# A change to a kernel

A Trainium2 kernel in raw Bass. Each change is traced through the code before it is run; then its result is given, and at the end why.

## The inputs

The reference program's inputs, by name, type and shape:

~~~text
x: float32 [16, 512, 128]
adj: float32 [512, 512]
L0_gnn_alpha_train: float32 [512]
L0_gnn_w: float32 [128, 128]
L0_gnn_d: float32 [128]
L0_gnn_fc_in_w: float32 [128, 128]
L0_gnn_fc_in_b: float32 [128]
L1_gnn_W1: float32 [128, 128]
L1_gnn_b1: float32 [128]
L1_gnn_W2: float32 [128, 128]
L1_gnn_b2: float32 [128]
~~~

## The kernel

This version passes the check below. Parts that the changes do not touch are left out, as marked.

~~~python
import numpy as np
import concourse.bass as bass
from concourse import mybir
from contextlib import ExitStack
F32 = mybir.dt.float32
ALU = mybir.AluOpType
ACT = mybir.ActivationFunctionType
AX = mybir.AxisListType
P = 128
N = 512
T = N // P
D = 128
B = 16
C = B * D
STEPS = 8
DT = 1.0 / STEPS
LEAF = 16
LEVELS = [32, 64, 128, 256, 512]
EPS = 2.0 ** -24
LN_EPS = 1e-5
TINY = 1e-34
BIG = 1024.0
CHUNKS = 24
SWEEPS = 4
SMALLEST = 1e-17
CHAIN = 4
UNROLL = 4
NEWTON = 9
INV = 7
# ... lines 30 to 54 left out
class Chain:
    def __init__(self, eng, sem):
        self.eng, self.sem, self.n = eng, sem, 0
    def __call__(self, ins):
        self.post(ins)
        self.sync()
    def post(self, ins):
        ins.then_inc(self.sem, 1)
        self.n += 1
    def sync(self):
        self.eng.wait_ge(self.sem, self.n)
    def restart(self):
        self.sync()
        self.eng.sem_clear(self.sem)
        self.n = 0
def take(eng, sem):
    eng.wait_ge(sem, 1)
    eng.sem_clear(sem)
def wide(ap, n):
    return ap.unsqueeze(2).broadcast_to([ap.shape[0], ap.shape[1], n])
def eig_gnn(nc, x, adj, alpha, w, d, fcw, fcb, W1, b1, W2, b2, consts, out, stop=99):
    ctx = ExitStack()
    with ctx:
        def sb(name, shape):
            return ctx.enter_context(nc.sbuf_tensor(name, shape, F32))
        def sem(name):
            return ctx.enter_context(nc.semaphore(name))
        ps = [ctx.enter_context(nc.psum_tensor(f"ps{i}", [P, N], F32)) for i in range(8)]
        ident = sb("ident", [P, P + 1])
        iota = sb("iota", [P, N])
        step = sb("step", [P, 2 * N])
# ... lines 86 to 91 left out
        before = sb("before", [P, T, N])
# ... lines 93 to 111 left out
        A = sb("A", [P, T, N])
        AsT = sb("AsT", [P, T, N])
        U = sb("U", [P, T, N])
        m1 = sb("m1", [P, T, N])
        m2 = sb("m2", [P, T, N])
        m3 = sb("m3", [P, T, N])
        drow = sb("drow", [P, N])
        erow = sb("erow", [P, N + 2])
        am = sb("am", [P, N + 8])
        qrow = sb("qrow", [P, N])
        small = sb("small", [P, 64])
        NL = N // LEAF
# ... lines 124 to 141 left out
        Vt = sb("Vt", [P, T, N])
        lam = sb("lam", [P, T])
        junk = sb("junk", [P, N])
        junk_a = sb("junk_a", [P, N])
# ... lines 146 to 161 left out
        s_col = sem("s_col")
        s_p = sem("s_p")
        s_row = sem("s_row")
        s_am = sem("s_am")
        s_xn = sem("s_xn")
        s_n2 = sem("s_n2")
        s_nrm = sem("s_nrm")
        s_au = sem("s_au")
        s_tv = sem("s_tv")
# ... lines 171 to 259 left out
        split = ctx.enter_context(nc.sbuf_tensor("split", [P, 4, 2 * T], BF16))
# ... lines 261 to 268 left out
        NPART = 3
        m1w = m1[:, :, :].rearrange("p t n -> p (t n)")
        lnv = sb("lnv", [P, 4, B])
        WG, WN, WNt, WX = (before[:, i, :].rearrange("p (a b) -> p a b", a=T) for i in range(T))
        WXt, WB, WBt, WS1 = (notafter[:, i, :].rearrange("p (a b) -> p a b", a=T) for i in range(T))
        WS2 = junk_a[:, :].rearrange("p (a b) -> p a b", a=T)
        WX1, WX2 = WG[:, :, :].rearrange("p a b -> p (a b)"), WN[:, :, :].rearrange("p a b -> p (a b)")
        feat = [m3[:, 0, :], m3[:, 1, :]]
        hid = [m3[:, 2, :], m3[:, 3, :]]
        def windows(b):
            wl = max(b, P)
            return [(w, wl, range(w // P, (w + wl) // P)) for w in range(0, N, wl)]
        def window(b, j):
            wl = max(b, P)
            w0 = j * P // wl * wl
            return slice(w0, w0 + wl)
        def while_leaves_left(eng, more, ready, sweep, after=None):
            left = eng.alloc_register("leaves_left")
            eng.wait_ge(ready, 1)
            eng.sem_clear(ready)
            with eng.Fori(0, CHUNKS):
                eng.reg_load(left, more[0:1, 0:1].bitcast(mybir.dt.int32))
                with eng.If_ne(left, 0):
                    with eng.Fori(0, SWEEPS):
                        sweep()
                    if after:
                        after()
                    take(eng, ready)
        am2 = Vt[:, :, :].rearrange("p t n -> p (t n)")[:, 0:N + 8]
        XN, AL, N2, NRM, NZ, SG, BETA, DLT, NDL, H2, R2, S, NKAP, NR2, INZ, RN = (small[:, i:i + 1] for i in range(16))
        QN = small[:, 24:25]
        ucol, ucol0, pcol, qc, qc2, uc2, acol, xcol, anext = (c4[:, i, :] for i in (0, 1, 2, 3, 4, 5, 6, 7, 8))
        @block.sync
        def _(sp):
            sp.dma_start(m1[:, :, :], adj.rearrange("(j p) n -> p j n", p=P)).then_inc(ld_adj, 16)
            n = 0
            for dst, name in ((ident[:, :], "c_ident"), (step[:, :], "c_step"), (iota[:, :], "c_iota"),
                              (leafsel[:, :], "c_leaf"), (base4[:, :, :], "c_base"), (own[:, :, :], "c_own"),
                              (sib[:, :, :], "c_sib"), (upper[:, :], "c_upper"), (lower[:, :], "c_lower"),
                              (eye[:, :, :], "c_eye"), (before[:, :, :], "c_before"), (notafter[:, :, :], "c_notafter")):
                src = consts[name]
                if len(dst.shape) == 3:
                    src = src.rearrange("p (a b) -> p a b", a=dst.shape[1])
                sp.dma_start(dst, src).then_inc(ld_c, 16)
            sp.dma_start(al4[:, :], alpha.rearrange("(j p) -> p j", p=P), allow_slow_non_contiguous=True).then_inc(ld_w, 16)
            for dst, src in ((dcol, d), (b1col, b1)):
                sp.dma_start(dst[:, :], src.rearrange("(p o) -> p o", o=1)).then_inc(ld_w, 16)
            for dst, src in ((fcb_r, fcb), (b2_r, b2)):
                sp.dma_start(dst[:, :], src.partition_broadcast(P)).then_inc(ld_w, 16)
            for dst, src in ((wmat, w), (fcw_s, fcw), (W1s, W1), (W2s, W2)):
                sp.dma_start(dst[:, :], src).then_inc(ld_w, 16)
            for j in range(T):
                sp.dma_start(xs[:, j, :].rearrange("p (b d) -> p b d", b=B),
                             x[:, j * P:(j + 1) * P, :].rearrange("b p d -> p b d")).then_inc(ld_x, 16)
            sp.wait_ge(s_adjfree, 2)
            sp.dma_start(m1[:, :, :], consts["c_below"].rearrange("p (a b) -> p a b", a=T)).then_inc(ld_t, 16)
            sp.dma_start(m2[:, :, :], consts["c_next"].rearrange("p (a b) -> p a b", a=T)).then_inc(ld_t, 16)
            if stop <= 2:
                sp.wait_ge(s_tri, 1)
                return
            sp.wait_ge(s_leaf, 1)
            sp.wait_ge(s_vz, 1)
            sp.wait_ge(s_zdone, 1)
            per = P // LEAF
            for b in range(NL):
                p0 = (b % per) * LEAF
                sp.dma_start(Vt[p0:p0 + LEAF, b // per, b * LEAF:(b + 1) * LEAF], Zq[b:b + 1, :, :]).then_inc(s_v, 16)
            for j in range(T):
                sp.dma_start(lam[:, j:j + 1], lamq[j * per:(j + 1) * per, :]).then_inc(s_v, 16)
            if stop <= 3:
                sp.wait_ge(s_v, 16 * (NL + T))
                return
            if stop <= 4:
                sp.wait_ge(s_vn, len(LEVELS))
                return
            for m in range(T):
                sp.wait_ge(s_y, m + 1)
                sp.dma_start(out[:, m * P:(m + 1) * P, :].rearrange("b p d -> p b d"),
                             xs[:, m, :].rearrange("p (b d) -> p b d", b=B)).then_inc(s_out, 16)
            sp.wait_ge(s_out, 16 * T)
        @block.tensor
        def _(pe):
# ... lines 351 to 358 left out
            for m in range(T):
# ... lines 360 to 362 left out
                last.then_inc(s_at, 1)
            def spread(bank, column, t=0):
                for j in range(t, T):
                    last = nc.tensor.transpose(bank[:, j * P:(j + 1) * P], column[:, j:j + 1].broadcast_to([P, P]),
                                               ident[:, 0:P])
                return last
            def spread_column(t):
                take(pe, s_col)
                spread(ps[0], acol, t).then_inc(s_row, 1)
            def spread_product(t):
                take(pe, s_p)
                spread(ps[1], pcol, t).then_inc(s_au, 1)
            pe.wait_ge(s_dg, 1)
            spread(ps[0], c4[:, 10, :]).then_inc(s_dr, 1)
# ... lines 377 to 417 left out
            pe.wait_ge(s_xe0, 2 * B)
            def euler(grp, piece):
                m, i = piece // 4, piece % 4
                if piece == 0:
# ... lines 422 to 449 left out
            def count_left():
                take(pe, s_left)
                nc.tensor.matmul(ps[0][0:1, 0:1], qs[:, 8:9], ones[0:NL, 0:1], start=True, stop=True).then_inc(s_leftp, 1)
# ... lines 453 to 596 left out
        def _(pool):
            if stop <= 2:
                return
            z = Chain(pool, s_z)
            ts, tt = nc.gpsimd.tensor_scalar, nc.gpsimd.tensor_tensor
            nc.gpsimd.memset(zt[:, :, :], 0.0).then_inc(s_rotd, 1)
            def sweep():
                take(pool, s_rot)
                for i in range(LEAF - 2, -1, -1):
                    sn, cs = rots[:, i, 0:1], rots[:, i, 1:2]
                    z.post(ts(zt[:, 0, :], Zq[:, i + 1, :], cs, None, ALU.mult))
                    z.post(ts(zt[:, 1, :], Zq[:, i, :], sn, None, ALU.mult))
                    z.post(ts(zt[:, 2, :], Zq[:, i, :], cs, None, ALU.mult))
                    z(ts(zt[:, 3, :], Zq[:, i + 1, :], sn, None, ALU.mult))
                    z.post(tt(Zq[:, i + 1, :], zt[:, 0, :], zt[:, 1, :], ALU.add))
                    z(tt(Zq[:, i, :], zt[:, 2, :], zt[:, 3, :], ALU.subtract))
                z.restart()
                nc.gpsimd.tensor_copy(zt[:, 0, 0:1], zt[:, 1, 0:1]).then_inc(s_rotd, 1)
            while_leaves_left(pool, more_g, s_moreg, sweep)
            nc.gpsimd.tensor_copy(zt[:, 2, 0:1], zt[:, 3, 0:1]).then_inc(s_zdone, 1)
        @block.scalar
        def _(act):
            def layernorm_scalar(done):
                for j in range(T):
                    act.wait_ge(s_lnc, done + j + 1)
                    nc.scalar.activation(m1w[:, :], hT[:, j * C:(j + 1) * C] if done else h[:, j, :],
                                         ACT.Square).then_inc(s_lnq, 1)
                    act.wait_ge(s_lnv, done + j + 1)
                    nc.scalar.activation(lnv[:, 1, :], lnv[:, 0, :], ACT.Sqrt).then_inc(s_lns, 1)
            act.wait_ge(s_dsq, 1)
            nc.scalar.activation(c4[:, 9, :], c4[:, 8, :], ACT.Sqrt).then_inc(s_sq, 1)
            def householder(t, odd):
                row_k = (am, am2)[odd]
                take(act, s_am)
                nc.scalar.activation(junk_a[:, t * P:N], row_k[:, t * P:N], ACT.Square, accum_out=XN).then_inc(s_xn, 1)
                take(act, s_n2)
                nc.scalar.activation(NRM, N2, ACT.Sqrt).then_inc(s_nrm, 1)
            act.wait_ge(ld_w, 16 * 9)
            nc.scalar.activation(c4[:, 13, :], al4[:, :], ACT.Exp, scale=-1.0).then_inc(s_exp, 1)
            act.wait_ge(s_ast, 1)
            for m in range(T):
                last = nc.scalar.activation(AsT[:, m, :], ps[1 + m][:, :], ACT.Copy)
            last.then_inc(s_at2, 1)
            for n in range(2 * B):
                b = n % B
                if n == 2 * B - 1:
                    nc.scalar.activation(junk_a[:, 0:1], ones[:, 0:1], ACT.Copy).then_inc(s_et, 1)
                act.wait_ge(s_xt0, n + 1)
                nc.scalar.activation(hT[:, b * N:(b + 1) * N], ps[2 + b % 4][:, :], ACT.Copy).then_inc(s_xe0, 1)
            def store_state(grp, piece):
                if piece % 4 == 3:
                    take(act, s_tb)
                    b = ((grp - 1) % 4) * 4 + piece // 4
                    nc.scalar.activation(hT[:, b * N:(b + 1) * N], ps[6 + (piece // 4) % 2][:, :],
                                         ACT.Copy).then_inc(s_et, 1)
                if piece == 15:
                    take(act, s_mb)
                    for m in range(T):
                        last = nc.scalar.activation(h[:, m, grp * N:(grp + 1) * N], ps[2 + m][:, :], ACT.Copy)
                    last.then_inc(s_eh, 1)
            for t in range(T):
                with act.Fori(0, 2):
                    for grp in range(4):
                        for piece in range(16):
                            householder(t, piece % 2)
                            store_state(grp, piece)
            layernorm_scalar(0)
            if stop <= 2:
                return
            def sweep():
                take(act, s_q1)
                nc.scalar.activation(qs[:, 1:2], qs[:, 0:1], ACT.Sqrt).then_inc(s_q1r, 1)
                for i in range(LEAF - 2, -1, -1):
                    take(act, s_qr)
                    nc.scalar.activation(qr[:, 1, i:i + 1], qr[:, 0, i:i + 1], ACT.Sqrt).then_inc(s_qrr, 1)
                    if i == LEAF - 8:
                        take(act, s_q2)
                        nc.scalar.activation(qs[:, 3:4], qs[:, 2:3], ACT.Sqrt).then_inc(s_q2r, 1)
            while_leaves_left(act, more_a, s_morea, sweep)
            if stop <= 3:
                return
            for li, b in enumerate(LEVELS):
                act.wait_ge(s_zzq, li + 1)
                nc.scalar.activation(rows[9][:, 1:N + 1], rows[4][:, 1:N + 1], ACT.Sqrt).then_inc(s_tau, 1)
                act.wait_ge(s_btp, li + 1)
                for i in range(T):
                    win = window(b, i)
                    last = nc.scalar.activation(m3[:, i, win], ps[i][:, win], ACT.Copy)
                last.then_inc(s_bt, 1)
                act.wait_ge(s_xq, li + 1)
# ... lines 687 to 693 left out
                for j in range(T):
                    win = window(b, j)
                    last = nc.scalar.activation(Vt[:, j, win], ps[j][:, win], ACT.Copy)
                last.then_inc(s_vn, 1)
            if stop <= 4:
# ... lines 699 to 719 left out
        def _(dve):
# ... lines 721 to 736 left out
            c(nc.vector.tensor_scalar(pos, deg, 0.0, None, ALU.is_gt))
            nc.vector.tensor_scalar(dmx, deg, TINY, None, ALU.max).then_inc(s_dsq, 1)
            dve.wait_ge(s_sq, 1)
            c(nc.vector.reciprocal(dis, dsq))
# ... lines 741 to 766 left out
            dve.wait_ge(s_as, 1)
            nc.vector.tensor_copy(junk[:, 0:1], ones[:, 0:1]).then_inc(s_adjfree, 2)
            dve.wait_ge(ld_w, 16 * 9)
            c(nc.vector.tensor_scalar(dcol[:, :], dcol[:, :], 0.0, 1.0, ALU.max, ALU.min))
            dve.wait_ge(s_wt, 1)
            c.post(nc.vector.tensor_copy(wT[:, :], ps[6][:, 0:P]))
# ... lines 773 to 786 left out
                                                 op0=ALU.mult, op1=ALU.add))
            for n in range(B):
                j, grp = n % T, n // T
                dve.wait_ge(s_h0, n + 1)
                nc.vector.tensor_tensor(h[:, j, grp * N:(grp + 1) * N].rearrange("p (b d) -> p b d", b=4),
                                        ps[2 + n % 4][:, :].rearrange("p (b d) -> p b d", b=4),
                                        fcb_r[:, :].unsqueeze(1).broadcast_to([P, 4, D]), ALU.add).then_inc(s_he0, 1)
            nc.vector.tensor_copy(junk[:, 0:1], ones[:, 0:1]).then_inc(s_eh, 1)
            dve.wait_ge(ld_t, 32)
            h_ = Chain(dve, s_tv)
            stt, ts, tt = nc.vector.scalar_tensor_tensor, nc.vector.tensor_scalar, nc.vector.tensor_tensor
            column = lambda tab, t, k: tab[:, t:T, bass.ds(k, 1)].rearrange("p j o -> p (j o)")
            def householder(t, kk, odd, last=False):
                c0 = P * t
                k = c0 + kk
                nk = k if last else k + 1
                u_row, u_before = ((am, am2), (am2, am))[odd]
                w = slice(c0, N)
                on = slice(t, T)
                def update_q(j):
                    h_.post(stt(out=A[:, j, w], in0=qrow[:, w], scalar=uc2[:, j:j + 1], in1=A[:, j, w],
                                op0=ALU.mult, op1=ALU.add))
                def update_u(j):
                    if j < T:
                        h_.post(stt(out=A[:, j, w], in0=u_before[:, w], scalar=qc2[:, j:j + 1], in1=A[:, j, w],
                                    op0=ALU.mult, op1=ALU.add))
                def product(j):
                    if j < T:
                        h_.post(stt(out=m3[:, j, w], in0=A[:, j, w], scalar=1.0, in1=u_row[:, w],
                                    op0=ALU.mult, op1=ALU.mult, accum_out=xcol[:, j:j + 1]))
                for j in range(t, T):
                    update_q(j)
                take(dve, s_row)
                tt(u_row[:, w], ps[0][:, w], step[:, bass.ds(N - 2 - kk, N - c0)], ALU.mult).then_inc(s_am, 1)
                h_.post(nc.vector.tensor_copy(drow[:, bass.ds(k, 1)], ps[0][:, bass.ds(k, 1)]))
                h_.post(nc.vector.tensor_copy(AL, ps[0][:, bass.ds(nk, 1)]))
                h_(tt(ucol0[:, on], acol[:, on], column(m1, t, k), ALU.mult))
                update_u(t)
                h_.post(ts(SG, AL, 0.0, -1.0, ALU.is_ge, ALU.mult))
                update_u(t + 1)
                take(dve, s_xn)
                h_(stt(out=H2, in0=AL, scalar=AL, in1=XN, op0=ALU.mult, op1=ALU.add))
                ts(N2, H2, TINY, None, ALU.max).then_inc(s_n2, 1)
                update_u(t + 2)
                update_u(t + 3)
                h_.post(ts(NZ, XN, 0.0, None, ALU.is_gt))
                h_(ts(INZ, XN, 0.0, None, ALU.is_equal))
                product(t)
                take(dve, s_nrm)
                h_(nc.vector.reciprocal(RN, NRM))
                product(t + 1)
                h_(stt(out=RN, in0=RN, scalar=N2, in1=NRM, op0=ALU.mult, op1=ALU.add))
                product(t + 2)
                h_(stt(out=BETA, in0=SG, scalar=0.5, in1=RN, op0=ALU.add, op1=ALU.mult))
                product(t + 3)
                h_(stt(out=DLT, in0=BETA, scalar=AL, in1=NZ, op0=ALU.subtract, op1=ALU.mult))
                h_(ts(NDL, DLT, -1.0, None, ALU.mult))
                stt(out=pcol[:, on], in0=column(A, t, nk), scalar=NDL, in1=xcol[:, on],
                    op0=ALU.mult, op1=ALU.add).then_inc(s_p, 1)
                h_.post(nc.vector.tensor_copy(u_row[:, bass.ds(k + 1, 1)], NDL))
                h_.post(stt(out=H2, in0=DLT, scalar=DLT, in1=XN, op0=ALU.mult, op1=ALU.add))
                h_.post(stt(out=ucol[:, on], in0=column(m2, t, k), scalar=NDL, in1=ucol0[:, on],
                            op0=ALU.mult, op1=ALU.add))
                h_(tt(erow[:, bass.ds(k, 1)], AL, DLT, ALU.add))
                h_.post(nc.vector.tensor_copy(column(U, t, k), ucol[:, on]))
                h_(tt(H2, H2, INZ, ALU.add))
                h_(nc.vector.reciprocal(R2, H2))
                h_(ts(NR2, R2, -2.0, None, ALU.mult))
                h_.post(ts(uc2[:, on], ucol[:, on], NR2, None, ALU.mult))
                take(dve, s_au)
                h_(stt(out=junk[:, w], in0=ps[1][:, w], scalar=1.0, in1=u_row[:, w],
                       op0=ALU.mult, op1=ALU.mult, accum_out=S))
                h_(ts(NKAP, S, R2, -1.0, ALU.mult, ALU.mult))
                h_.post(stt(out=qc[:, on], in0=ucol[:, on], scalar=NKAP, in1=pcol[:, on], op0=ALU.mult, op1=ALU.add))
                if last:
                    h_.restart()
                    return
                h_(stt(out=QN, in0=NDL, scalar=NKAP, in1=ps[1][:, bass.ds(k + 1, 1)], op0=ALU.mult, op1=ALU.add))
                h_.post(ts(qc2[:, on], qc[:, on], NR2, None, ALU.mult))
                h_(stt(out=anext[:, on], in0=uc2[:, on], scalar=QN, in1=column(A, t, k + 1), op0=ALU.mult, op1=ALU.add))
                stt(out=acol[:, on], in0=qc2[:, on], scalar=NDL, in1=anext[:, on],
                    op0=ALU.mult, op1=ALU.add).then_inc(s_col, 1)
                h_(stt(out=qrow[:, w], in0=u_row[:, w], scalar=NKAP, in1=ps[1][:, w], op0=ALU.mult, op1=ALU.add))
            for blank in (qrow[:, :], am2, uc2, qc2, acol):
                h_.post(nc.vector.memset(blank, 0.0))
            h_(nc.vector.tensor_copy(anext, column(A, 0, 0)))
            h_.restart()
            nc.vector.tensor_copy(acol, anext).then_inc(s_col, 1)
            for t in range(T):
                with dve.Fori(0, P if t < T - 1 else P - UNROLL, UNROLL) as kk:
                    for n in range(UNROLL):
                        householder(t, kk + n, n % 2)
                    h_.restart()
            for n in range(UNROLL):
                householder(T - 1, P - UNROLL + n, n % 2, n == UNROLL - 1)
            h_(nc.vector.memset(erow[:, N - 1:N + 2], 0.0))
            nc.vector.tensor_copy(junk[:, 0:1], ones[:, 0:1]).then_inc(s_tri, 1)
            if stop <= 2:
                return
            ln = Chain(dve, s_ln)
            per_batch = lambda ap: ap.rearrange("p (b d) -> p b d", b=B)
            def layernorm(j, done, a, b, centred, result):
                mean, var, sd = lnv[:, 2, :], lnv[:, 0, :], lnv[:, 1, :]
                if b is not None:
                    ln(nc.vector.tensor_tensor(centred, a, b, ALU.add))
                ln(nc.vector.tensor_reduce(mean, per_batch(centred), AX.X, ALU.add))
                ln(nc.vector.tensor_scalar(mean, mean, 1.0 / D, None, ALU.mult))
# ... lines 894 to 899 left out
                dve.wait_ge(s_lns, done + j + 1)
                ln(nc.vector.reciprocal(lnv[:, 3, :], sd))
                return nc.vector.tensor_tensor(per_batch(result), per_batch(centred), wide(lnv[:, 3, :], D), ALU.mult)
            dve.wait_ge(s_eh, 1)
            for j in range(T):
                ln(layernorm(j, 0, xs[:, j, :], h[:, j, :], h[:, j, :], xs[:, j, :]))
            q = Chain(dve, s_q)
            def magnitude(out, x):
                return nc.vector.scalar_tensor_tensor(out=out, in0=x, scalar=-1.0, in1=x, op0=ALU.mult, op1=ALU.max)
            U32 = mybir.dt.uint32
            R = NL
            nc.vector.memset(Vt[:, :, :], 0.0).then_inc(s_vz, 1)
            ae, dleaf, eleaf = m3[:, 0, :], m3[:, 1, :], m3[:, 2, :]
            q(magnitude(ae, erow[:, 0:N]))
            q.post(nc.vector.tensor_copy(dleaf, drow[:, :]))
            q(nc.vector.tensor_copy(eleaf, erow[:, 0:N]))
            q.post(nc.vector.memset(eleaf[:, LEAF - 1::LEAF], 0.0))
            q(nc.vector.tensor_tensor(dleaf[:, LEAF - 1:N - LEAF:LEAF], dleaf[:, LEAF - 1:N - LEAF:LEAF],
# ... lines 918 to 928 left out
            LEFT, REV, FWD, RF = S1(8), S1(9), S1(10), S1(11)
# ... lines 930 to 932 left out
            D_, E_ = Dq[:, 0:LEAF], Eq[:, 0:LEAF]
# ... lines 934 to 944 left out
            W_ = lambda i: qw[:, i, :]
# ... lines 946 to 948 left out
            V_ = lambda i: qr[:, i, 0:LEAF]
            at = lambda tab, i: qr[:, tab, i:i + 1]
            X, ROOT, RI, U_, NSG, MAG, TT, FF, PP, GT, BM, GG, EM, SE, INJ, ER = range(16)
# ... lines 952 to 965 left out
            def picked(acc, arr, onehot, scratch):
                q.post(stt(out=scratch, in0=arr, scalar=1.0, in1=onehot, op0=ALU.mult, op1=ALU.mult, accum_out=acc))
# ... lines 968 to 972 left out
            def two_by_two(n):
# ... lines 974 to 999 left out
                elif n == 6:
                    ts(S1(2), HN, TINY, None, ALU.max).then_inc(s_q2, 1)
                    q.post(tt(RZ, RZ, RT1, ALU.add))
                    q.post(ts(SC, CS, 0.0, 2.0, ALU.is_ge, ALU.mult))
# ... lines 1004 to 1038 left out
            def rotation(i):
# ... lines 1040 to 1056 left out
                SIN, COS = qraw[:, i, 0:1], qraw[:, i, 1:2]
# ... lines 1058 to 1070 left out
            def sweep():
# ... lines 1072 to 1097 left out
                q(tt(SG1, DIF, EL, ALU.mult))
                ts(S1(0), S1(0), TINY, None, ALU.max).then_inc(s_q1, 1)
                q.post(ts(SG1, SG1, 0.0, 2.0, ALU.is_ge, ALU.mult))
                q.post(ts(SG2, SG2, -1.0, None, ALU.add))
# ... lines 1102 to 1139 left out
            def count_left():
                nc.vector.tensor_copy(S1(62), S1(61)).then_inc(s_left, 1)
                take(dve, s_leftp)
                nc.vector.tensor_copy(more_a[:, :], ps[0][0:1, 0:1]).then_inc(s_morea, 1)
                nc.vector.tensor_copy(more_g[:, :], ps[0][0:1, 0:1]).then_inc(s_moreg, 1)
                nc.vector.tensor_copy(more_p[:, :], ps[0][0:1, 0:1]).then_inc(s_morep, 1)
                nc.vector.tensor_copy(more_d[:, :], ps[0][0:1, 0:1]).then_inc(s_mored, 1)
# ... lines 1147 to 1151 left out
            L = lambda i: lanes[:, i, :]
# ... lines 1153 to 1156 left out
            def own_value(dst, src):
                for j in range(T):
                    g.post(stt(out=junk[:, j * P:(j + 1) * P], in0=src[:, j * P:(j + 1) * P], scalar=1.0,
                               in1=ident[:, 0:P], op0=ALU.mult, op1=ALU.mult, accum_out=dst[:, j:j + 1]))
                g.sync()
            sg, ae2, u = qrow, am[:, 0:N], U_row
            ORG = small[:, 20:21]
            OWN, LOWOWN, OWNPEN = own_m[:, 0, :], own_m[:, 1, :], own_m[:, 2, :]
# ... lines 1165 to 1177 left out
            for li, b in enumerate(LEVELS):
# ... lines 1179 to 1192 left out
                g.sync()
                nc.vector.tensor_copy(small[:, 23:24], small[:, 22:23]).then_inc(s_z1, 1)
                dve.wait_ge(s_zr, li + 1)
                bl, bz, tol, tol2 = blk(0), blk(1), blk(2), blk(3)
# ... lines 1197 to 1240 left out
                g(ts(split[:, 3, 0:T], key4, BIG / 2, None, ALU.is_ge))
                nc.vector.tensor_copy(small[:, 23:24], small[:, 22:23]).then_inc(s_par, 1)
                dve.wait_ge(s_sr, li + 1)
                zs, ds, z2, zz, w, fl, cc, pv, tau = (row(i) for i in (0, 1, 2, 4, 5, 6, 7, 8, 9))
# ... lines 1245 to 1257 left out
                for n in range(CHAIN + 1):
# ... lines 1259 to 1276 left out
                    g(tt(fl, t1, pv, ALU.mult))
                nc.vector.tensor_copy(small[:, 23:24], small[:, 22:23]).then_inc(s_zzq, 1)
                dve.wait_ge(s_tau, li + 1)
                zsig, nss = row(5), row(8)
# ... lines 1281 to 1292 left out
                for r in range(T):
# ... lines 1294 to 1299 left out
                    g(tt(m2[:, r, most], m2[:, r, most], prod[:, most], ALU.subtract))
                nc.vector.tensor_copy(small[:, 23:24], small[:, 22:23]).then_inc(s_bm, 1)
                dall = row(12)
                g.post(tt(t1, after_of(7), after_of(7), ALU.mult))
# ... lines 1304 to 1309 left out
                g(tt(t1, t1, after_of(6), ALU.mult))
                g.post(tt(dall, t1, dp, ALU.add))
                g(tt(kp, kp, t2, ALU.mult))
                zf2, pen, dpen = row(2), row(3), row(4)
                g(tt(zsig, zsig, kp, ALU.mult))
                g.post(ts(pen, kp, -BIG, BIG, ALU.mult, ALU.add))
                if b < P:
                    tiles = lambda r: r.rearrange("p (q t) -> p q t", t=P)
                    over = lambda m: m.unsqueeze(1).broadcast_to([P, T, P])
                    g(tt(tiles(zsig), tiles(zsig), over(own[:, li, :]), ALU.mult))
                    g.post(tt(tiles(pen), tiles(pen), over(OWNPEN), ALU.add))
                g(tt(zf2, zsig, zsig, ALU.mult))
                g(tt(dpen, dall, pen, ALU.add))
                d4, act4, rho4, s24, nxt4 = (L(i) for i in range(9, 14))
                own_value(d4, dall)
                own_value(act4, kp)
                if b < P:
                    g(nc.vector.tensor_copy(each(t1), wide(rho, b)))
                    own_value(rho4, t1)
                else:
                    for j in range(T):
                        q_ = j * P // b
                        g.post(nc.vector.tensor_copy(rho4[:, j:j + 1], ae2[:, q_ * b + b // 2 - 1:q_ * b + b // 2]))
                for j in range(T):
                    win = window(b, j)
                    g.post(nc.vector.tensor_reduce(s24[:, j:j + 1], zf2[:, win], AX.X, ALU.add))
                    g(tt(m1[:, j, win], dpen[:, win], notafter[:, j, win], ALU.add))
                    g(nc.vector.tensor_reduce(nxt4[:, j:j + 1], m1[:, j, win], AX.X, ALU.min))
                last4, nlast, g4, h4, org4, t4, lo, hi, gR, gL = (L(i) for i in range(14, 24))
                F, Fp, a_, bb, H, Hp, neg, npos, q16, x1 = (L(i) for i in (24, 25, 26, 27, 28, 29, 30, 31, 32, 33))
                right, nright, nact, sum1, sum2 = (L(i) for i in range(34, 39))
                g(ts(last4, nxt4, BIG / 2, None, ALU.is_gt))
                g.post(ts(nlast, last4, -1.0, 1.0, ALU.mult, ALU.add))
                g(tt(g4, nxt4, d4, ALU.subtract))
                g.post(tt(x1, rho4, s24, ALU.mult))
                g(tt(g4, g4, nlast, ALU.mult))
                g.post(ts(nact, act4, -1.0, 1.0, ALU.mult, ALU.add))
                g(tt(x1, x1, last4, ALU.mult))
                g(tt(g4, g4, x1, ALU.add))
                g(tt(g4, g4, act4, ALU.mult))
                g(tt(g4, g4, nact, ALU.add))
                g(ts(h4, g4, 0.5, None, ALU.mult))
                wl = max(b, P)
                Dm = A[:, :, 0:wl]
                Rm = inv[:, :, 0:wl]
                def shifted(origin):
                    for j in range(T):
                        win = window(b, j)
                        g.post(stt(out=Dm[:, j, :], in0=dall[:, win], scalar=origin[:, j:j + 1], in1=pen[:, win],
                                   op0=ALU.subtract, op1=ALU.add))
                    g.sync()
                def secular(at, slope):
                    g(tt(Rm, Dm, wide(at, wl), ALU.subtract))
                    g(nc.vector.reciprocal(Rm, Rm))
                    for j in range(T):
                        g.post(stt(out=m2w[:, j, 0:wl], in0=Rm[:, j, :], scalar=1.0, in1=zf2[:, window(b, j)],
                                   op0=ALU.mult, op1=ALU.mult, accum_out=sum1[:, j:j + 1]))
                    g.sync()
                    if slope:
                        for j in range(T):
                            g.post(stt(out=m1[:, j, 0:wl], in0=Rm[:, j, :], scalar=1.0, in1=m2w[:, j, 0:wl],
                                       op0=ALU.mult, op1=ALU.mult, accum_out=sum2[:, j:j + 1]))
                        g.sync()
                        g.post(tt(Fp, sum2, rho4, ALU.mult))
                    g(tt(F, sum1, rho4, ALU.mult))
                    g(ts(F, F, 1.0, None, ALU.add))
                shifted(d4)
                secular(h4, False)
                g(ts(neg, F, 0.0, None, ALU.is_lt))
                g(tt(x1, nlast, act4, ALU.mult))
                g(tt(right, neg, x1, ALU.mult))
                g.post(ts(nright, right, -1.0, 1.0, ALU.mult, ALU.add))
                g(tt(neg, neg, right, ALU.subtract))
                g.post(tt(org4, right, nxt4, ALU.mult))
                g(tt(x1, nright, d4, ALU.mult))
                g.post(tt(org4, org4, x1, ALU.add))
                g(tt(neg, neg, right, ALU.subtract))
                g.post(tt(gR, right, g4, ALU.mult))
                g.post(tt(gL, nright, g4, ALU.mult))
                g(tt(lo, h4, neg, ALU.mult))
                g.post(tt(hi, lo, h4, ALU.add))
                g(stt(out=t4, in0=h4, scalar=0.5, in1=lo, op0=ALU.mult, op1=ALU.add))
                shifted(org4)
                for n in range(NEWTON):
                    secular(t4, True)
# ... lines 1395 to 1400 left out
                    g.post(tt(H, a_, bb, ALU.mult))
                    g(tt(x1, a_, nlast, ALU.mult))
                    g.post(tt(Fp, Fp, H, ALU.mult))
                    g(tt(x1, bb, x1, ALU.subtract))
                    g.post(tt(H, H, F, ALU.mult))
                    g(tt(x1, x1, F, ALU.mult))
                    g(tt(Hp, x1, Fp, ALU.add))
                    g.post(nc.vector.copy_predicated(lo, neg.bitcast(U32), t4))
                    g(nc.vector.reciprocal(Hp, Hp))
                    g.post(nc.vector.copy_predicated(hi, npos.bitcast(U32), t4))
                    g(tt(x1, H, Hp, ALU.mult))
                    g(tt(q16, hi, lo, ALU.subtract))
                    g.post(ts(q16, q16, 1.0 / 16, None, ALU.mult))
                    g(tt(x1, t4, x1, ALU.subtract))
                    g.post(tt(neg, q16, neg, ALU.mult))
                    g(tt(npos, q16, npos, ALU.mult))
                    g.post(tt(neg, hi, neg, ALU.subtract))
                    g(tt(npos, lo, npos, ALU.add))
                    g(tt(x1, x1, neg, ALU.min))
                    g(tt(t4, x1, npos, ALU.max))
                g(tt(x1, t4, act4, ALU.mult))
                g.post(tt(lam[:, :], org4, x1, ALU.add))
                g(stt(out=x1, in0=nact, scalar=BIG / 3, in1=x1, op0=ALU.mult, op1=ALU.add))
                g(tt(Rm, Dm, wide(x1, wl), ALU.subtract))
                g(nc.vector.reciprocal(Rm, Rm))
                for j in range(T):
                    win = window(b, j)
                    g(tt(m1[:, j, win], Rm[:, j, :], zsig[:, win], ALU.mult))
                    g.post(stt(out=m2w[:, j, 0:wl], in0=m1[:, j, win], scalar=1.0, in1=m1[:, j, win],
                               op0=ALU.mult, op1=ALU.mult, accum_out=sum1[:, j:j + 1]))
                g.sync()
                ts(L(29), sum1, TINY, None, ALU.max).then_inc(s_xq, 1)
                dve.wait_ge(s_xs, li + 1)
                g(nc.vector.reciprocal(sum2, L(30)))
                g(tt(sum2, sum2, act4, ALU.mult))
                for j in range(T):
                    win = window(b, j)
                    mine = slice(j * P, (j + 1) * P)
                    g(ts(m1[:, j, win], m1[:, j, win], sum2[:, j:j + 1], None, ALU.mult))
                    g(stt(out=m1[:, j, mine], in0=ident[:, 0:P], scalar=nact[:, j:j + 1], in1=m1[:, j, mine],
                          op0=ALU.mult, op1=ALU.add))
                nc.vector.tensor_copy(small[:, 23:24], small[:, 22:23]).then_inc(s_x, 1)
            if stop <= 4:
                return
            dve.wait_ge(s_vn, len(LEVELS))
            dve.wait_ge(s_wyp, 1)
# ... lines 1447 to 1449 left out
            for grp in range(T):
                g.post(stt(out=junk[:, grp * P:(grp + 1) * P], in0=ps[4][:, grp * P:(grp + 1) * P], scalar=1.0, in1=ident[:, 0:P],
                           op0=ALU.mult, op1=ALU.mult, accum_out=dg4[:, grp:grp + 1]))
            g.post(tt(WN, bank(4), four(upper[:, :]), ALU.mult))
            g(tt(WNt, bank(4), four(lower[:, :]), ALU.mult))
            g(ts(iv4, dg4, 0.0, None, ALU.is_equal))
            g(stt(out=iv4, in0=dg4, scalar=0.5, in1=iv4, op0=ALU.mult, op1=ALU.add))
            g(nc.vector.reciprocal(iv4, iv4))
            for grp in range(T):
                g.post(ts(WX[:, grp, :], ident[:, 0:P], iv4[:, grp:grp + 1], None, ALU.mult))
                g.post(ts(WXt[:, grp, :], ident[:, 0:P], iv4[:, grp:grp + 1], None, ALU.mult))
            g.restart()
            with dve.Fori(0, INV) as s:
# ... lines 1463 to 1471 left out
                g.restart()
            nc.vector.tensor_copy(small[:, 23:24], small[:, 22:23]).then_inc(s_wyi, 1)
            for n, grp in enumerate(reversed(range(T))):
                dve.wait_ge(s_q3, n + 1)
# ... lines 1476 to 1496 left out
_INS = ["x", "adj", "L0_gnn_alpha_train", "L0_gnn_w", "L0_gnn_d", "L0_gnn_fc_in_w", "L0_gnn_fc_in_b",
        "L1_gnn_W1", "L1_gnn_b1", "L1_gnn_W2", "L1_gnn_b2"]
STOP = 99
def kernel(**inputs):
# ... lines 1501 to 1504 left out
    for name in _INS:
        a = np.ascontiguousarray(inputs[name])
        arrays[f"in_{name}"] = a
        args.append(nc.dram_tensor(f"in_{name}", a.shape, mybir.dt.from_np(a.dtype), kind="ExternalInput").ap())
    for name, table in shape_constants().items():
        a = np.ascontiguousarray(table, dtype=np.float32)
        arrays[name] = a
        consts[name] = nc.dram_tensor(name, a.shape, F32, kind="ExternalInput").ap()
    out = nc.dram_tensor("out_0", (B, N, D), F32, kind="ExternalOutput").ap()
# ... lines 1514 to 1517 left out
~~~

## The check

Each version is built for the chip and then run in the instruction-level simulator with its race detector on. The run must end, and the outputs must be finite and agree with the reference within bounds. A version can fail by a data race, a semaphore race, a deadlock, NaN or inf, wrong values, a read of memory that it has not written, or a refusal by the build. The simulator fills memory that was never written with NaN and refuses most reads of bytes that still belong to an earlier tile.

## Change 1, to the kernel above

~~~diff
--- before.py
+++ after.py
@@ -294,9 +294,8 @@
                     if after:
                         after()
                     take(eng, ready)
-        am2 = Vt[:, :, :].rearrange("p t n -> p (t n)")[:, 0:N + 8]
         XN, AL, N2, NRM, NZ, SG, BETA, DLT, NDL, H2, R2, S, NKAP, NR2, INZ, RN = (small[:, i:i + 1] for i in range(16))
-        QN = small[:, 24:25]
+        KAP, AL2, XNI = (small[:, i:i + 1] for i in (24, 25, 26))
         ucol, ucol0, pcol, qc, qc2, uc2, acol, xcol, anext = (c4[:, i, :] for i in (0, 1, 2, 3, 4, 5, 6, 7, 8))
         @block.sync
         def _(sp):
@@ -625,10 +624,9 @@
                     nc.scalar.activation(lnv[:, 1, :], lnv[:, 0, :], ACT.Sqrt).then_inc(s_lns, 1)
             act.wait_ge(s_dsq, 1)
             nc.scalar.activation(c4[:, 9, :], c4[:, 8, :], ACT.Sqrt).then_inc(s_sq, 1)
-            def householder(t, odd):
-                row_k = (am, am2)[odd]
+            def householder(t):
                 take(act, s_am)
-                nc.scalar.activation(junk_a[:, t * P:N], row_k[:, t * P:N], ACT.Square, accum_out=XN).then_inc(s_xn, 1)
+                nc.scalar.activation(junk_a[:, t * P:N], am[:, t * P:N], ACT.Square, accum_out=XN).then_inc(s_xn, 1)
                 take(act, s_n2)
                 nc.scalar.activation(NRM, N2, ACT.Sqrt).then_inc(s_nrm, 1)
             act.wait_ge(ld_w, 16 * 9)
@@ -658,7 +656,7 @@
                 with act.Fori(0, 2):
                     for grp in range(4):
                         for piece in range(16):
-                            householder(t, piece % 2)
+                            householder(t)
                             store_state(grp, piece)
             layernorm_scalar(0)
             if stop <= 2:
@@ -796,89 +794,93 @@
             h_ = Chain(dve, s_tv)
             stt, ts, tt = nc.vector.scalar_tensor_tensor, nc.vector.tensor_scalar, nc.vector.tensor_tensor
             column = lambda tab, t, k: tab[:, t:T, bass.ds(k, 1)].rearrange("p j o -> p (j o)")
-            def householder(t, kk, odd, last=False):
-                c0 = P * t
-                k = c0 + kk
+            def householder(w0, kk, last=False):
+                t = w0 // P
+                k = w0 + kk
                 nk = k if last else k + 1
-                u_row, u_before = ((am, am2), (am2, am))[odd]
-                w = slice(c0, N)
+                w = slice(w0, N)
                 on = slice(t, T)
-                def update_q(j):
-                    h_.post(stt(out=A[:, j, w], in0=qrow[:, w], scalar=uc2[:, j:j + 1], in1=A[:, j, w],
-                                op0=ALU.mult, op1=ALU.add))
-                def update_u(j):
-                    if j < T:
-                        h_.post(stt(out=A[:, j, w], in0=u_before[:, w], scalar=qc2[:, j:j + 1], in1=A[:, j, w],
-                                    op0=ALU.mult, op1=ALU.add))
                 def product(j):
                     if j < T:
-                        h_.post(stt(out=m3[:, j, w], in0=A[:, j, w], scalar=1.0, in1=u_row[:, w],
+                        h_.post(stt(out=m3[:, j, w], in0=A[:, j, w], scalar=1.0, in1=am[:, w],
                                     op0=ALU.mult, op1=ALU.mult, accum_out=xcol[:, j:j + 1]))
-                for j in range(t, T):
-                    update_q(j)
+                def update_p(j):
+                    if j < T:
+                        h_.post(stt(out=A[:, j, w], in0=ps[1][:, w], scalar=uc2[:, j:j + 1], in1=A[:, j, w],
+                                    op0=ALU.mult, op1=ALU.add))
                 take(dve, s_row)
-                tt(u_row[:, w], ps[0][:, w], step[:, bass.ds(N - 2 - kk, N - c0)], ALU.mult).then_inc(s_am, 1)
-                h_.post(nc.vector.tensor_copy(drow[:, bass.ds(k, 1)], ps[0][:, bass.ds(k, 1)]))
+                h_.post(tt(am[:, w], ps[0][:, w], step[:, bass.ds(N - 2 - kk, N - w0)], ALU.mult))
                 h_.post(nc.vector.tensor_copy(AL, ps[0][:, bass.ds(nk, 1)]))
-                h_(tt(ucol0[:, on], acol[:, on], column(m1, t, k), ALU.mult))
-                update_u(t)
-                h_.post(ts(SG, AL, 0.0, -1.0, ALU.is_ge, ALU.mult))
-                update_u(t + 1)
+                h_(nc.vector.tensor_copy(drow[:, bass.ds(k, 1)], ps[0][:, bass.ds(k, 1)]))
+                tt(ucol0[:, on], acol[:, on], column(m1, t, k), ALU.mult).then_inc(s_am, 1)
+                h_.post(ts(AL2, AL, AL, TINY, ALU.mult, ALU.max))
+                h_.post(ts(SG, AL, 0.0, 0.5, ALU.is_ge, ALU.subtract))
+                product(t)
+                product(t + 1)
                 take(dve, s_xn)
-                h_(stt(out=H2, in0=AL, scalar=AL, in1=XN, op0=ALU.mult, op1=ALU.add))
-                ts(N2, H2, TINY, None, ALU.max).then_inc(s_n2, 1)
-                update_u(t + 2)
-                update_u(t + 3)
+                h_.sync()
+                tt(N2, AL2, XN, ALU.add).then_inc(s_n2, 1)
+                product(t + 2)
                 h_.post(ts(NZ, XN, 0.0, None, ALU.is_gt))
-                h_(ts(INZ, XN, 0.0, None, ALU.is_equal))
-                product(t)
+                h_(stt(out=XNI, in0=XN, scalar=0.0, in1=XN, op0=ALU.is_equal, op1=ALU.add))
                 take(dve, s_nrm)
-                h_(nc.vector.reciprocal(RN, NRM))
-                product(t + 1)
+                h_.post(nc.vector.reciprocal(RN, NRM))
+                product(t + 3)
+                h_.sync()
                 h_(stt(out=RN, in0=RN, scalar=N2, in1=NRM, op0=ALU.mult, op1=ALU.add))
-                product(t + 2)
-                h_(stt(out=BETA, in0=SG, scalar=0.5, in1=RN, op0=ALU.add, op1=ALU.mult))
-                product(t + 3)
-                h_(stt(out=DLT, in0=BETA, scalar=AL, in1=NZ, op0=ALU.subtract, op1=ALU.mult))
-                h_(ts(NDL, DLT, -1.0, None, ALU.mult))
+                h_(tt(BETA, SG, RN, ALU.mult))
+                h_(stt(out=NDL, in0=BETA, scalar=AL, in1=NZ, op0=ALU.add, op1=ALU.mult))
                 stt(out=pcol[:, on], in0=column(A, t, nk), scalar=NDL, in1=xcol[:, on],
                     op0=ALU.mult, op1=ALU.add).then_inc(s_p, 1)
-                h_.post(nc.vector.tensor_copy(u_row[:, bass.ds(k + 1, 1)], NDL))
-                h_.post(stt(out=H2, in0=DLT, scalar=DLT, in1=XN, op0=ALU.mult, op1=ALU.add))
-                h_.post(stt(out=ucol[:, on], in0=column(m2, t, k), scalar=NDL, in1=ucol0[:, on],
-                            op0=ALU.mult, op1=ALU.add))
-                h_(tt(erow[:, bass.ds(k, 1)], AL, DLT, ALU.add))
-                h_.post(nc.vector.tensor_copy(column(U, t, k), ucol[:, on]))
-                h_(tt(H2, H2, INZ, ALU.add))
-                h_(nc.vector.reciprocal(R2, H2))
+                h_.post(stt(out=H2, in0=NDL, scalar=NDL, in1=XNI, op0=ALU.mult, op1=ALU.add))
+                h_.post(nc.vector.tensor_copy(am[:, bass.ds(k + 1, 1)], NDL))
+                h_(stt(out=ucol[:, on], in0=column(m2, t, k), scalar=NDL, in1=ucol0[:, on],
+                       op0=ALU.mult, op1=ALU.add))
+                h_.post(nc.vector.reciprocal(R2, H2))
+                h_.post(tt(erow[:, bass.ds(k, 1)], AL, NDL, ALU.subtract))
+                h_(nc.vector.tensor_copy(column(U, t, k), ucol[:, on]))
                 h_(ts(NR2, R2, -2.0, None, ALU.mult))
                 h_.post(ts(uc2[:, on], ucol[:, on], NR2, None, ALU.mult))
                 take(dve, s_au)
-                h_(stt(out=junk[:, w], in0=ps[1][:, w], scalar=1.0, in1=u_row[:, w],
+                if last:
+                    h_.sync()
+                    return
+                h_.sync()
+                h_.post(stt(out=anext[:, on], in0=uc2[:, on], scalar=ps[1][:, bass.ds(k + 1, 1)],
+                            in1=column(A, t, k + 1), op0=ALU.mult, op1=ALU.add))
+                h_(stt(out=junk[:, w], in0=ps[1][:, w], scalar=1.0, in1=am[:, w],
                        op0=ALU.mult, op1=ALU.mult, accum_out=S))
-                h_(ts(NKAP, S, R2, -1.0, ALU.mult, ALU.mult))
-                h_.post(stt(out=qc[:, on], in0=ucol[:, on], scalar=NKAP, in1=pcol[:, on], op0=ALU.mult, op1=ALU.add))
-                if last:
-                    h_.restart()
-                    return
-                h_(stt(out=QN, in0=NDL, scalar=NKAP, in1=ps[1][:, bass.ds(k + 1, 1)], op0=ALU.mult, op1=ALU.add))
+                h_.post(tt(KAP, S, NR2, ALU.mult))
+                update_p(t + 1)
+                h_.sync()
+                h_.post(stt(out=qc[:, on], in0=ucol[:, on], scalar=KAP, in1=pcol[:, on], op0=ALU.mult, op1=ALU.add))
+                update_p(t + 2)
+                h_.sync()
                 h_.post(ts(qc2[:, on], qc[:, on], NR2, None, ALU.mult))
-                h_(stt(out=anext[:, on], in0=uc2[:, on], scalar=QN, in1=column(A, t, k + 1), op0=ALU.mult, op1=ALU.add))
+                update_p(t + 3)
+                h_.sync()
                 stt(out=acol[:, on], in0=qc2[:, on], scalar=NDL, in1=anext[:, on],
                     op0=ALU.mult, op1=ALU.add).then_inc(s_col, 1)
-                h_(stt(out=qrow[:, w], in0=u_row[:, w], scalar=NKAP, in1=ps[1][:, w], op0=ALU.mult, op1=ALU.add))
-            for blank in (qrow[:, :], am2, uc2, qc2, acol):
-                h_.post(nc.vector.memset(blank, 0.0))
+                update_p(t)
+                h_.sync()
+                for j in range(t, T):
+                    h_.post(stt(out=A[:, j, w], in0=am[:, w], scalar=qc2[:, j:j + 1], in1=A[:, j, w],
+                                op0=ALU.mult, op1=ALU.add))
+                h_.sync()
             h_(nc.vector.tensor_copy(anext, column(A, 0, 0)))
             h_.restart()
             nc.vector.tensor_copy(acol, anext).then_inc(s_col, 1)
-            for t in range(T):
-                with dve.Fori(0, P if t < T - 1 else P - UNROLL, UNROLL) as kk:
+            for w0 in range(0, N, P // 2):
+                if w0 % P:
+                    h_(nc.vector.memset(am[:, w0 - P // 2:w0], 0.0))
+                    h_.restart()
+                final = w0 == N - P // 2
+                with dve.Fori(0, P // 2 - (UNROLL if final else 0), UNROLL) as kk:
                     for n in range(UNROLL):
-                        householder(t, kk + n, n % 2)
+                        householder(w0, kk + n)
                     h_.restart()
             for n in range(UNROLL):
-                householder(T - 1, P - UNROLL + n, n % 2, n == UNROLL - 1)
+                householder(w0, P // 2 - UNROLL + n, n == UNROLL - 1)
             h_(nc.vector.memset(erow[:, N - 1:N + 2], 0.0))
             nc.vector.tensor_copy(junk[:, 0:1], ones[:, 0:1]).then_inc(s_tri, 1)
             if stop <= 2:
@@ -1337,7 +1339,7 @@
                     g(nc.vector.tensor_reduce(nxt4[:, j:j + 1], m1[:, j, win], AX.X, ALU.min))
                 last4, nlast, g4, h4, org4, t4, lo, hi, gR, gL = (L(i) for i in range(14, 24))
                 F, Fp, a_, bb, H, Hp, neg, npos, q16, x1 = (L(i) for i in (24, 25, 26, 27, 28, 29, 30, 31, 32, 33))
-                right, nright, nact, sum1, sum2 = (L(i) for i in range(34, 39))
+                right, nright, nact, sum1, sum2, far = (L(i) for i in range(34, 40))
                 g(ts(last4, nxt4, BIG / 2, None, ALU.is_gt))
                 g.post(ts(nlast, last4, -1.0, 1.0, ALU.mult, ALU.add))
                 g(tt(g4, nxt4, d4, ALU.subtract))
@@ -1353,9 +1355,10 @@
                 Dm = A[:, :, 0:wl]
                 Rm = inv[:, :, 0:wl]
                 def shifted(origin):
+                    g(stt(out=far, in0=nact, scalar=-BIG / 3, in1=origin, op0=ALU.mult, op1=ALU.add))
                     for j in range(T):
                         win = window(b, j)
-                        g.post(stt(out=Dm[:, j, :], in0=dall[:, win], scalar=origin[:, j:j + 1], in1=pen[:, win],
+                        g.post(stt(out=Dm[:, j, :], in0=dall[:, win], scalar=far[:, j:j + 1], in1=pen[:, win],
                                    op0=ALU.subtract, op1=ALU.add))
                     g.sync()
                 def secular(at, slope):
@@ -1419,8 +1422,7 @@
                     g(tt(x1, x1, neg, ALU.min))
                     g(tt(t4, x1, npos, ALU.max))
                 g(tt(x1, t4, act4, ALU.mult))
-                g.post(tt(lam[:, :], org4, x1, ALU.add))
-                g(stt(out=x1, in0=nact, scalar=BIG / 3, in1=x1, op0=ALU.mult, op1=ALU.add))
+                g(tt(lam[:, :], org4, x1, ALU.add))
                 g(tt(Rm, Dm, wide(x1, wl), ALU.subtract))
                 g(nc.vector.reciprocal(Rm, Rm))
                 for j in range(T):
~~~

### Trace

1. Hunks in order.
   - Names: `am2` and `QN` go. `KAP, AL2, XNI` take `small` columns 24 to 26.
   - ACT `householder(t)` always reads `am`.
   - DVE `householder` is rewritten: `w0` moves in 64s, updates run at the end of each step and read `ps[1]` directly, `s_am` moves to the `ucol0` instruction, and the scalar algebra changes.
   - The opening memsets go. The loop becomes eight half-tile loops, with a memset of `am` at odd halves.
   - `far = L(39)` is added. `shifted` subtracts it, and the old `x1` shift is dropped.

2. Trip counts. `w0` is 0, 64, ..., 448, with `kk` 0..63. At 448 the loop covers 0..59 and the tail 60..63. The total is 512, and each tile gets 128. ACT runs 2*4*16 = 128 per `t`, so the handshakes pair. The last step raises no `s_col`, as its early return precedes that line; the old version also returned before it.

3. Is `am` complete when ACT reads it? Its `tt` is posted, `h_(...drow...)` waits for the whole count, and only then does `ucol0` issue with `.then_inc(s_am, 1)`. ACT's read therefore follows the write. `ucol0` is outside the chain, but `s_am` leads to ACT's `s_xn`, which DVE takes before `ucol` reads `ucol0`. Both orders hold.

4. ACT reads `am[:, t*P:N]`, while DVE writes only from `w0`. At `w0=64`, columns 0..63 hold old entries and would spoil `XN`. `memset(am[:, w0 - P // 2:w0], 0.0)` clears exactly those, and `h_.restart()` waits before the next `s_am`. ACT's earlier read ended before `s_xn` was taken. At `w0=128` ACT starts at 128, so no clear is needed. At 448 columns 384..447 are cleared. The first trip writes 0..511 in full, so no unwritten byte is read.

5. Mask index: the slice starts at `N-2-kk` with length `N-w0`. For `kk=0, w0=0` it is 510..1021; for `kk=63, w0=64` it is 447..894. Both lie within 1024. The local index of k+1 is kk+1 in each, so the mask's alignment is the old one. Position k+1 is later filled with `NDL`, inside `w` except at k=511, where it is column 512 of the 520-wide `am`.

6. Scalars. `SG` is +0.5 or -0.5, the negative of the old `SG+0.5`. So `BETA` flips, and `NDL=(BETA+AL)*NZ` equals the old `-DLT`; `erow=AL-NDL` matches. `XNI=(XN==0)+XN` makes `H2` the old sum. `N2=max(AL²,TINY)+XN` stays positive. At k=511 `am` is zero, so `XN=0`, `NDL=0`, `H2=1`: no division by zero.

7. Waits of that stretch. `AL2` and `SG` are posted and `h_.sync()` precedes `N2`. `N2` goes through `s_n2` and `s_nrm` before `RN` reads it. `RN`'s reciprocal is followed by `product(t+3)` and a sync, which also covers every `xcol` before `pcol`. The `am[k+1]` copy follows that sync and `s_xn`, so neither ACT nor a product still reads `am`. `R2` follows the full wait at `ucol`, so `H2` is done; `NR2` follows a full wait too. The Trainium skill's Vector engine page warns that program order does not make a same-engine read-after-write safe; every such pair here has a wait.

8. Algebra of the update. Old: A + NR2(u qᵀ + q uᵀ), with q = p - S·R2·u. New: A + uc2·pᵀ + qc2·uᵀ, with `KAP=S*NR2`, that is -2·S·R2, and qc = u·KAP + p. Expanding gives the same matrix. Next column: `anext` takes uc2·p[k+1] and `acol` adds qc2·u[k+1], with u[k+1]=NDL. It matches, apart from rounding.

9. Does `update_p` corrupt `column(A, t, k+1)` before `anext` reads it? `anext` is posted, then the `junk` instruction with `h_` waits for all, and only then come `update_p(t+1)`, `(t+2)`, `(t+3)`, `(t)`. The final u-updates follow `h_.sync()`, so each row has both writes ordered. For t=3 only `update_p(t)` is real. A closing sync precedes the next step's products. Each `uc2` and `qc2` column from t on is written before use, so the removed memsets are not needed.

10. PSUM. `ps[1]` is read up to `update_p(t)`, after `s_col` has fired. PE then writes `ps[0]`, another bank; `ps[1]` is rewritten only after the next `s_p`, which lies beyond the syncs. Reads of `ps[0]` end before `s_am`. No collision between these accesses is visible.

11. Half-tile width. With `w0=64`, rows 0..63 of tile 0 keep stale columns below 64. Products use `A[:, j, w]`, and `column` reads k+1 ≥ 65, so stale columns are not read. Those rows have a `ucol` that the mask `m1` (loaded from `c_below`) should zero; their `pcol` comes from entries already annihilated, as it did with the old width.

12. Operand legality: `scalar=ps[1][:, bass.ds(k + 1, 1)]` is a `[P,1]` pointer scalar in PSUM at a register offset, beside two SBUF tensors starting at partition 0. The PSUM page limits tensor inputs to one and says pointer scalars do not count. The Trainium skill does not say whether a pointer scalar may take a register-held address; the old line read the same slice as `in1`. This is an open build risk.

13. Chain state. In the last step `h_.sync()` replaces `restart()`; the count continues into the `erow` memset, so its wait is still exact. Each unrolled body ends with a restart, so a loop trip begins at 0. The odd-half memset also ends in a restart.

14. `shifted`. For an inactive lane `far = origin - 341.3`, so Dm gains +341.3, where the old final step gave -341.3. `Rm` stays finite provided the entries are well under 341, as the old shift also needed. `sum2` times `act4` zeroes the row and the identity term fills it, so the sign is immaterial. Newton for such lanes now sees F near 1, and `t4*act4` discards the result; lines 1395 to 1400 are left out. Active lanes have `nact=0` and see `far=origin`. `x1` is waited for before `Rm`.

15. `L(39)` needs 40 rows in `lanes`, whose declaration is left out, so this is undecided. `small` has 64 columns, so 24 to 26 fit. `qrow` no longer gets written here and is reused as `sg`; its later writer is also in left-out lines.

16. Forecast: no printed line shows a fault. The riskiest new access is ACT's read of `am` across a half tile, closed by the memset and `restart`; next is the register-held pointer scalar in PSUM, which the builder could refuse, then the unseen size of `lanes`. A pass is expected.

Verdict before the run: it passes the check (chance of passing: 77 in 100).

### Result

The version passed the check.

## Why change 1 passed

A near version failed with a data race:

~~~text
RaceCondition: Single-core race (core 0)
WRITE(A) without proper synchronization with prior op READ(A) which is DVE instruction #108, but this WRITE is only synchronized with DVE instructions through #107.
Prior Instruction I-7129 : DVE TensorScalarPtr wait:S[s_tv]>=31 out=[dt.float32@c4_set+24:[[64, 128], [1, 4]]] in=[dt.float32@c4_set+16:[[64, 128], [1, 4]], dt.float32@small_set+8:[[64, 128], [1, 1]], dt.float32@A_set:R[DVE_tmp_7094][[2048, 128], [512, 4]]] op0=AluOpType.mult reverse0=False op1=AluOpType.add reverse1=False apply_transpose=False is_tensor_scalar_addr=False is_scalar_tensor_tensor=True is_tensor_tensor_scan=False negate_second_output=False  update:S[s_col]++1
[cut]
~~~

From that version to this one:

~~~diff
--- before.py
+++ after.py
@@ -846,18 +846,22 @@
                     h_.sync()
                     return
+                h_.sync()
+                h_.post(stt(out=anext[:, on], in0=uc2[:, on], scalar=ps[1][:, bass.ds(k + 1, 1)],
+                            in1=column(A, t, k + 1), op0=ALU.mult, op1=ALU.add))
                 h_(stt(out=junk[:, w], in0=ps[1][:, w], scalar=1.0, in1=am[:, w],
                        op0=ALU.mult, op1=ALU.mult, accum_out=S))
                 h_.post(tt(KAP, S, NR2, ALU.mult))
+                update_p(t + 1)
+                h_.sync()
+                h_.post(stt(out=qc[:, on], in0=ucol[:, on], scalar=KAP, in1=pcol[:, on], op0=ALU.mult, op1=ALU.add))
+                update_p(t + 2)
+                h_.sync()
+                h_.post(ts(qc2[:, on], qc[:, on], NR2, None, ALU.mult))
+                update_p(t + 3)
+                h_.sync()
+                stt(out=acol[:, on], in0=qc2[:, on], scalar=NDL, in1=anext[:, on],
+                    op0=ALU.mult, op1=ALU.add).then_inc(s_col, 1)
                 update_p(t)
                 h_.sync()
-                h_.post(stt(out=qc[:, on], in0=ucol[:, on], scalar=KAP, in1=pcol[:, on], op0=ALU.mult, op1=ALU.add))
-                update_p(t + 1)
-                h_.sync()
-                h_.post(ts(qc2[:, on], qc[:, on], NR2, None, ALU.mult))
-                update_p(t + 2)
-                update_p(t + 3)
-                h_.sync()
-                stt(out=acol[:, on], in0=qc2[:, on], scalar=NDL, in1=column(A, t, k + 1),
-                    op0=ALU.mult, op1=ALU.add).then_inc(s_col, 1)
                 for j in range(t, T):
                     h_.post(stt(out=A[:, j, w], in0=am[:, w], scalar=qc2[:, j:j + 1], in1=A[:, j, w],
~~~

The easiest break is the read of `column(A, t, k + 1)` while `A` is about to be rewritten. The rule, as the message puts it for two DVE instructions: a write must be synchronized with the earlier read, even on the same engine.

In the near version the `acol` instruction read that column itself. Its only increment was `s_col`, so it never counted in `s_tv`. The row updates from `am` and `qc2` followed with no wait that covered it.

The message fits. The prior instruction writes `c4_set+24` (`acol`), reads `c4_set+16` (`qc2`), `small_set+8` (`NDL`) and `A_set`, and updates `s_col`. The write is ordered only through #107, while the read is #108. The writing instruction is cut off; it is likely the first `in0=am[:, w]` update.

In this version `anext` makes the read with `h_.post`, and the `junk` instruction's `h_` waits for it before any `update_p`. `acol` then reads only `qc2`, `NDL` and `anext`, so `update_p(t)` and the row updates may follow it without waiting on `s_col`. Those three are rewritten only in the next step, after `take(dve, s_row)`, which PE raises after taking `s_col`. The value is kept: `anext` adds the `uc2` times `ps[1]` term that `update_p` would have added.

On a chip. No chip run of this version is shown, and a pass in the simulator leaves that open.

The trace in hindsight. Step 9 decided it: `anext` is posted, and the `junk` wait precedes every `update_p`. It framed the danger as a corrupted value; the near run reports the same pair type as an unordered read and write. The trace did not list what the unchained `acol` still reads. One clause of step 4 does not stand beside step 6: columns 0..63 were last written at k=63 through `step` entries 447..510, the same entries that must be zero for step 6's zero `am` at k=511, so if step 6 holds those columns already hold zeros and would not spoil `XN`; the memset then does no harm and is not what keeps `XN` right. The pass settles for build and simulator the register-held pointer scalar in PSUM (step 12) and the room for `L(39)` (step 15). Steps 14 and 15 leaned partly on left-out lines, as they say; step 6's zero `am` at k=511 rests on mask contents not printed.

To carry over. When an instruction signals another engine's semaphore instead of its own engine's chain, list every buffer it reads and check that each later same-engine write to it waits on something that covers that read.
